# A change to a kernel

A Trainium2 kernel in raw Bass. Each change is traced through the code before it is run; then its result is given, and at the end why.

## The inputs

From the reference program:

~~~python
kernel_name = 'mk_vit_tower_d1_tok_img1024_r4_0c5a11'
~~~

The reference program's inputs, by name, type and shape:

~~~text
x: float32 [16, 3, 96, 96]
L0_tok_weight: float32 [256, 768]
L0_tok_class_token: float32 [1, 1, 256]
L0_tok_pos_embedding: float32 [1, 1, 256]
L0_attn_Wqkv: float32 [256, 768]
L0_attn_Wout: float32 [256, 256]
L0_attn_bout: float32 [256]
L0_ffn_w_q: float32 [256, 512]
L0_ffn_w_k: float32 [256, 512]
L0_ffn_w_gate: float32 [256, 64]
L0_ffn_value_experts: float32 [8, 8, 256, 64]
L0_ffn_output_experts: float32 [8, 8, 64, 256]
~~~

## The kernel

This version passes the check below. Parts that the changes do not touch are left out, as marked.

~~~python
from contextlib import ExitStack
import numpy as np
import concourse.bass as bass
from concourse import mybir
from concourse.alu_op_type import AluOpType as ALU
ACT = mybir.ActivationFunctionType
AX = mybir.AxisListType.X
F32 = mybir.dt.float32
F32R = mybir.dt.float32r
BF16 = mybir.dt.bfloat16
U8 = mybir.dt.uint8
P = 128
B, CH, IMG, PATCH = 16, 3, 96, 16
SIDE = IMG // PATCH
NPATCH = SIDE * SIDE
S = NPATCH + 1
SE = S + S % 2
D = 256
KC = D // P
DIN = PATCH * PATCH * CH
DC = DIN // P
T = B * S
GI = 3
G = -(-B // GI)
R = GI * S
RL = -(-R // 16) * 16
TP = G * R
NT = -(-T // P)
HALF = T // 2
QH = B // 2 * SE
NH1, DH1 = 16, 16
NW = 3
PAIRS = NH1 // 2
JP = 4
RT = 2
JS = JP // RT
BI = 4
NB = B // BI
UN = KC * BI
NH2, DH2, NE = 8, 64, 8
C2 = NH2 // 2
QR = DH2 + S
OEU = 4
NOU = C2 * NE // OEU
MEU = 2
NMU = C2 * NE // MEU
NMR = 4
TI = [range(t * P // S, (min((t + 1) * P, T) - 1) // S + 1) for t in range(NT)]
TI_MAX = max(len(i) for i in TI)
TROWS = [min(P, T - t * P) for t in range(NT)]
ROUND = 12582912.0
Q_EPS = 1e-5
BIG = 3.0e38
_C = {}
# ... lines 55 to 59 left out
NCONST = _w
def shape_constants():
    c = np.zeros((P, NCONST), np.float32)
    def put(name, a):
        c[:a.shape[0], _C[name][0]:_C[name][0] + a.shape[1]] = a
# ... lines 65 to 81 left out
    put("rank", np.tile(np.arange(NE, 0, -1, dtype=np.float32), (P, 1)))
# ... lines 83 to 88 left out
def bcast(ap, axis, n):
    v = ap.unsqueeze(axis)
    shape = list(v.shape)
    shape[axis] = n
    return v.to_broadcast(shape)
def vit_block(nc, x, tokw, vecs, consts, wqkv, wout, w2, ve, oe, mask_rows, gate_rows, out):
    with ExitStack() as ctx:
        def sem(name):
            return ctx.enter_context(nc.semaphore(name))
        def sbuf(stack, name, shape, dt=F32, side="left"):
            return stack.enter_context(nc.sbuf_tensor(name, shape, dt, side=side))
        cst = sbuf(ctx, "cst", [P, NCONST])
# ... lines 101 to 107 left out
        w2hi = sbuf(w2s, "w2hi", [P, KC, W2C], F32R, "right")
        w2lo = sbuf(w2s, "w2lo", [P, KC, W2C], F32R, "right")
        NVR = 2
# ... lines 111 to 133 left out
        NQB = 3
        qb = sbuf(tok, "qb", [R, NQB, DIN], BF16)
        NQT = 4
# ... lines 137 to 157 left out
        rden = sbuf(proj, "rden", [P, UN * S], F32, "right")
        yT = sbuf(proj, "yT", [P, KC, TP], F32, "right")
        ed = sbuf(proj, "ed", [QR, RT, KC, BI, JS, S], F32, "right")
        en = sbuf(proj, "en", [QR, 2, 2, RT, KC, 2, JS, S], F32, "right")
        proj.close()
        first.close()
        last = ctx
        v2 = sbuf(last, "v2", [P, NT, NH2, DH2])
        x2hi = sbuf(ctx, "x2hi", [P, KC, TP], F32R)
        x2lo = sbuf(ctx, "x2lo", [P, KC, TP], F32R)
        h1T = sbuf(last, "h1T", [P, KC, TP])
        ez = sbuf(last, "ez", [P, NT, NH2 * NE])
        gate = sbuf(last, "gate", [P, NT, NH2, NE])
        gtop = sbuf(last, "gtop", [P, NT, NH2])
        geq = sbuf(last, "geq", [P, 2, NH2, NE])
        grk = sbuf(last, "grk", [P, 2, NH2])
        onehot = sbuf(last, "onehot", [P, NT, NH2, NE], U8)
        gm = sbuf(last, "gm", [P, NT, NH2, NE])
        gtopT = sbuf(last, "gtopT", [NH2, T])
        maskT = sbuf(last, "maskT", [NH2 * NE, T], BF16)
        gateb = sbuf(last, "gateb", [P, C2, T])
        sc = sbuf(last, "sc", [QR, 2, C2 * GI, S])
        pe2 = sbuf(last, "pe2", [QR, 2, C2 * GI, S])
        mx2 = sbuf(last, "mx2", [QR, 2, C2 * GI])
        sm2 = sbuf(last, "sm2", [QR, 2, C2 * GI])
        rs2 = sbuf(last, "rs2", [QR, 2, C2 * GI])
        prob = sbuf(last, "prob", [QR, C2, T])
        ptb = sbuf(last, "ptb", [P, NT, NH2, TI_MAX, S])
        qk = ExitStack()
        q2 = sbuf(qk, "q2", [P, C2, T])
        k2 = sbuf(qk, "k2", [P, C2, T])
        qk.close()
        yo = sbuf(last, "yo", [P, KC, 2, HALF])
        NOR, NOE = 4, 2
        def oe_units(name, n, dt):
            return [sbuf(last, f"{name}{u}", [P, OEU, D], dt) for u in n]
# ... lines 194 to 199 left out
        RAW = [0] + [(u - 1) % 2 for u in range(1, NOU)]
        w2s.close()
        NGR = 3
        ot = sbuf(last, "ot", [P, T], F32, "right")
        oT = sbuf(last, "oT", [P, 2, 2, T], F32R, "right")
        gx = sbuf(last, "gx", [P, NGR, 2, 2, HALF], F32R, "right")
        ps = ctx.enter_context(nc.psum_tensor("ps", [P, 8, 512], F32))
        x_in = [sem(f"x_in{g}") for g in range(G)]
        tokw_in, ident_in, const_in, vec_in, wqkv_in, w2_in, wout_in = (
            sem(n) for n in ("tokw_in", "ident_in", "const_in", "vec_in", "wqkv_in", "w2_in", "wout_in"))
        ve_in = [sem(f"ve_in{e}") for e in range(NVR)]
        oe_in = [sem(f"oe_in{e}") for e in range(NOR)]
        mask_out, gate_out, gateb_in = sem("mask_out"), sem("gate_out"), sem("gateb_in")
        mask_in = [sem(f"mask_in{w}") for w in range(NMR)]
        out_done = sem("out_done")
        names = """pool_setup ident_ready bias_ps bias_sb wabs tot_ps wscale clip_t tern_pre tern_ready sq_done msq_ready rrms_ready
            qpar dqs_ready amaxed yround_ready qb_ready qT_ps proj_ps h0_ready lnv_ready rstd_ready xhat_ready x1T_ps x1hi_ready
            x1lo_ready apart_zero keys_zero vblk_zero wqhi_ready wqlo_ready w2hi_ready w2lo_ready act_read rope_t proj1_ps qT2_sb
            s_ps exp_ready ahead_ready pv_ps den_ps rden_ready yT_ready yT_pad op_ps h0b_ready h1_ready x2T_ps x2hi_ready
            x2lo_ready qk2_ps qk2_ready gate_ps ez_ready gchain gm_ready gmT_ps gtopT_ready maskT_ready
            s2_ps sc_ready sub_ready e2_ready schain sc_zero rs_ready p2_ready pt_ps pv0_ps g0_ready pv2_ps ot_ready glo_ready ptb_ready vehi_ready velo_ready ve_ps sel0_ready sel_ready
            v2_ready oT_hi oThi_ready oTlo_ready g_ready main_ps oehi_ready oelo_ready acc_done out_ready qchain lnchain""".split()
        sm = {n: sem(n) for n in names}
        def cols(name, rows=P):
            a, b = _C[name]
            return cst[0:rows, a:b]
        def images(g):
            return min(GI, B - g * GI)
        def split3(pe, o, lhi, llo, rhi, rlo, start, stop):
            pe.matmul(o, llo, rhi, start=start, stop=False)
            pe.matmul(o, lhi, rlo, start=False, stop=False)
            return pe.matmul(o, lhi, rhi, start=False, stop=stop)
        NVI = 4
        NV = B // NVI
        def qk_set(hf, c):
            return [("qk", hf, c, kind) for kind in range(2)]
        PJ = qk_set(0, 0) + qk_set(0, 1) + [("v", m, 0, 0) for m in range(NV // 2)] + qk_set(1, 0)
        PJ += [("v", m, 0, 0) for m in range(NV // 2, NV)] + qk_set(1, 1)
        NPJ, NEARLY = len(PJ), KC * 2
        PJB = [0, 1] + [2, 3] + [4, 5] + [6, 7] + [4, 5] + [6, 7]
        PJPREV = [max([m for m in range(n) if PJB[m] == PJB[n]], default=-1) for n in range(NPJ)]
        RSTEPS = 8
        READS = [2, 3, 0, 1, *range(NEARLY, NPJ)]
        def unit(b, kind):
            return 2 * b + (kind if b else 1 - kind)
        def act_reads(n):
            return max(READS.index(m) for m in range(n + 1)) + 1
        def rope_reads(n):
            return RSTEPS * (len([j for j in PJ[:n] if j[0] == "qk"]) // 2) + 2
        QK2 = [(hf, c, kind) for hf in range(2) for c in range(C2) for kind in "kq"]
        PV_AT = 1
        PVB = [4 + 2 * ((c - 1) % 2) for c in range(C2)]
        EARLY = 2
        FRONT = EARLY * R
        QKT = [slice(0, FRONT), slice(FRONT, T)]
        NQ2 = 2 * C2
        QKB = [(7, 0, 1)[n % 3] for n in range(NQ2)] + [4 + n % 4 for n in range(NQ2)]
        OPB = [(7, 0), (7, D), (4, 0), (4, D), (6, 0), (6, D)]
        OP_AFTER = [2, 2, 3, 3, NB, NB]
        DENB = [5, 7, 5, 5]
        D_ORDER = [("pv", NB - 1), ("den", NB - 1), ("out", 2), ("out", 3), ("turn", 0), ("turn", 1), ("out", 4),
                   ("qk", 0), ("qk", 1), ("out", 5), ("qk", 2), ("qk", 3), ("turn", 2), ("turn", 3), ("qk", 4), ("qk", 5),
                   ("qk", 6), ("qk", 7), ("gate", 0), ("turn", 4), ("gate", 1), ("turn", 5),
                   ("gate", 2), ("gate", 3), ("qk", 8), ("qk", 9), ("gate", 4)]
        D_ORDER += [("qk", n) for n in range(10, 2 * NQ2)]
        GATES = [range(t, min(t + 2, NT)) for t in range(0, NT, 2)]
        LAST = (NE - 1) * NT
        JOBS = [(e, t, 0, NH2) for e in range(NE - 1) for t in range(NT)]
        JOBS += [(NE - 1, t, k, k + NH2 // 2) for k in (0, NH2 // 2) for t in range(NT)]
        NJ = len(JOBS)
        JBANK = [4 + n % 4 for n in range(NJ)]
        JPREV = [max([m for m in range(n) if JBANK[m] == JBANK[n]], default=-1) for n in range(NJ)]
        OE_EARLY = [NT * (NVR + 1) + 3, NT * (NVR + 2) + 3, LAST - 1]
        SOFT = [NT - 1 + NT * g for g in range(G)]
        LAG_MAX, LAG_SUM, LAG_TURN = 1, 4, 8
        TILE_G = [TI[t][-1] // GI for t in range(NT)]
        def soft_at(n, lag):
            return [g for g in range(G) if SOFT[g] + lag == n]
        def turn_at(n):
            return [t for t in range(NT) if SOFT[TILE_G[t]] + LAG_TURN == n]
        def groups_of(t):
            return -(-min((t + 1) * P, T) // R)
        START = [("turn", 0), ("turn", 1), ("total", 0), ("bias", 0), ("warm", 8), ("embed", 0), ("turn", 2), ("turn", 3), ("embed", 1),
                 ("turn", 4), ("embed", 2), ("turn", 5), ("x", 0), ("embed", 3), ("x", 1), ("embed", 4), ("x", 2),
                 ("embed", 5), ("x", 3), ("job", 0), ("x", 4), ("job", 1), ("x", 5), ("job", 2), ("job", 3)]
        NSTART = len([w for w in START if w[0] == "job"])
        block = ctx.enter_context(nc.Block())
        @block.sync
        def _(sp):
            def x_load(g):
                sp.dma_start(xp[:, g, :], x[g]).then_inc(x_in[g], 16)
            x_load(0)
            sp.dma_start(cst[:, 0:P], consts[:, 0:P]).then_inc(ident_in, 16)
            x_load(1)
            sp.dma_start(tw[:], tokw).then_inc(tokw_in, 16)
            x_load(2)
            x_load(3)
            sp.dma_start(cst[:, P:], consts[:, P:]).then_inc(const_in, 16)
            sp.dma_start(vrow[:], vecs).then_inc(vec_in, 16)
            x_load(4)
# ... lines 300 to 305 left out
            def ve_load(e):
                sp.wait_ge(sm["vehi_ready"], e - NVR + 1)
                sp.wait_ge(sm["velo_ready"], e - NVR + 1)
                sp.dma_start(veraw[:, e % NVR], ve[e]).then_inc(ve_in[e % NVR], 16)
            def oe_load(u):
                before = [v for v in range(u) if RAW[v] == RAW[u]]
                if before:
                    sp.wait_ge(sm["oehi_ready"], before[-1] + 1)
                    sp.wait_ge(sm["oelo_ready"], before[-1] + 1)
                sp.dma_start(oeraw[RAW[u]][:], oe[u]).then_inc(oe_in[u % NOR], 16)
            def mask_load(w):
                if w >= NMR:
                    sp.wait_ge(sm["glo_ready"], MEU * (w - NMR + 1))
                c, e = w * MEU // NE, w * MEU % NE
                for p_ in range(2):
                    r0 = (2 * c + p_) * NE + e
                    sp.dma_start(maskb[p_ * DH2:(p_ + 1) * DH2, w % NMR],
                                 bcast(mask_rows[r0:r0 + MEU], 0, DH2)).then_inc(mask_in[w % NMR], 16)
            ve_load(NVR)
            sp.wait_ge(sm["maskT_ready"], NT)
            sp.dma_start(mask_rows, maskT[:]).then_inc(mask_out, 16)
            sp.wait_ge(sm["gtopT_ready"], NT)
            sp.dma_start(gate_rows, gtopT[:]).then_inc(gate_out, 16)
            ve_load(NVR + 1)
# ... lines 330 to 356 left out
        def _(pool):
# ... lines 358 to 361 left out
            def qkv_lo(b):
                pool.wait_ge(sm["wqhi_ready"], b + 1)
                pool.tensor_tensor(wqlo[:, b], wqraw[:, b], wqhi[:, b].bitcast(F32),
                                   ALU.subtract).then_inc(sm["wqlo_ready"], 1)
            for g in range(G):
                pool.wait_ge(sm["sq_done"], g + 1)
                s_ = slice(g, g + 1)
                pool.tensor_scalar(msq[:, s_], ssq[:, s_], 1.0 / DIN, 1e-6, ALU.mult, ALU.add).then_inc(sm["msq_ready"], 1)
                pool.wait_ge(sm["msq_ready"], g + 1)
                pool.tensor_tensor(rrms[:, s_], msq[:, s_], half_neg[0:R, 0:1], ALU.pow).then_inc(sm["rrms_ready"], 1)
# ... lines 372 to 377 left out
            def w2_lo(n):
                pool.wait_ge(sm["w2hi_ready"], n + 1)
                part = slice(n % 2 * W2C // 2, (n % 2 + 1) * W2C // 2)
                pool.tensor_tensor(w2lo[:, n // 2, part], w2raw[:, n // 2, part], w2hi[:, n // 2, part].bitcast(F32),
                                   ALU.subtract).then_inc(sm["w2lo_ready"], 1)
            def rstd_of(which, g):
                pool.wait_ge(sm["lnv_ready"], which * G + g + 1)
                pool.tensor_tensor(rstd[:, which, g:g + 1], lnv[:, which, g:g + 1], half_neg[0:R, 0:1],
                                   ALU.pow).then_inc(sm["rstd_ready"], 1)
# ... lines 387 to 397 left out
            for g in range(G):
                pool.tensor_tensor(h[:, g], h[:, g], biasb[:, 1], ALU.add).then_inc(sm["h0b_ready"], 1)
            def ve_lo(e):
                if e >= NVR:
                    pool.wait_ge(sm["ve_ps"], NT * (e - NVR + 1))
                pool.wait_ge(sm["vehi_ready"], e + 1)
                pool.tensor_tensor(velo[:, e % NVR], veraw[:, e % NVR], vehi[:, e % NVR].bitcast(F32),
                                   ALU.subtract).then_inc(sm["velo_ready"], 1)
            for g in range(EARLY):
                rstd_of(1, g)
            pool.wait_ge(sm["xhat_ready"], G + EARLY)
            ve_lo(0)
            for g in range(EARLY, G):
                rstd_of(1, g)
            pool.wait_ge(sm["x2lo_ready"], G)
            ve_lo(1)
            def less_max(g):
                k, n = g % 2, C2 * images(g)
                pool.wait_ge(sm["sc_ready"], g + 1)
                pool.tensor_tensor(sc[:, k, 0:n], sc[:, k, 0:n], bcast(mx2[:, k, 0:n], 2, S),
                                   ALU.subtract).then_inc(sm["sub_ready"], 1)
            def probabilities(g):
                k, ni = g % 2, images(g)
                n = C2 * ni
                pool.wait_ge(sm["rs_ready"], g + 1)
                pool.tensor_tensor(prob[:, :, g * R:g * R + ni * S].rearrange("p c (i s) -> p c i s", s=S),
                                   pe2[:, k, 0:n].rearrange("p (c i) s -> p c i s", c=C2),
                                   bcast(rs2[:, k, 0:n].rearrange("p (c i) -> p c i", c=C2), 3, S),
                                   ALU.mult).then_inc(sm["p2_ready"], 1)
            def oe_lo(u):
                pool.wait_ge(sm["oehi_ready"], u + 1)
                pool.tensor_tensor(oelo[u % NOR][:], oeraw[RAW[u]][:], oehi[u % NOR][:].bitcast(F32),
                                   ALU.subtract).then_inc(sm["oelo_ready"], 1)
# ... lines 431 to 446 left out
        def _(act):
            def square(g):
                act.wait_ge(x_in[g], 16)
                if g >= 2:
                    act.wait_ge(sm["sq_done"], g - 1)
                act.activation(sqjunk[:, g % 2], xp[0:R, g], ACT.Square,
                               accum_out=ssq[:, g:g + 1]).then_inc(sm["sq_done"], 1)
            def round_up(g):
                act.wait_ge(sm["qpar"], g + 1)
                act.activation(xp[0:R, g], xp[0:R, g], ACT.Copy, bias=ROUND,
                               scale=qsc[:, g:g + 1]).then_inc(sm["yround_ready"], 1)
            def quantised_T(g):
                act.wait_ge(sm["qT_ps"], g + 1)
                if g >= NQT:
                    act.wait_ge(sm["proj_ps"], g - NQT + 1)
                src = ps[:, g % 2, :].bitcast(BF16)[:, 0:DC * (R + 1)].rearrange("p (c t) -> p c t", c=DC)
                act.activation(qT[:, g % NQT, :, 0:R], src[:, :, 0:R], ACT.Copy).then_inc(sm["qT2_sb"], 1)
            def x1_hi(g):
                act.wait_ge(sm["x1T_ps"], g + 1)
                n = images(g)
                act.activation(x1hi[:, :, g * GI:g * GI + n, 0:S],
                               ps[:, 4 + g % 2, 0:KC * R].rearrange("p (c i s) -> p c i s", c=KC, s=S)[:, :, 0:n],
                               ACT.Copy).then_inc(sm["x1hi_ready"], 1)
            def wq_hi(b):
                act.wait_ge(wqkv_in, 16)
                act.activation(wqhi[:, b], wqraw[:, b], ACT.Copy).then_inc(sm["wqhi_ready"], 1)
            def w2_hi(n):
                part = slice(n % 2 * W2C // 2, (n % 2 + 1) * W2C // 2)
                act.wait_ge(w2_in, 16)
                act.activation(w2hi[:, n // 2, part], w2raw[:, n // 2, part], ACT.Copy).then_inc(sm["w2hi_ready"], 1)
            def proj_read(n):
                what, a, c, kind = PJ[n]
# ... lines 479 to 496 left out
            def bias_rows():
                act.wait_ge(sm["bias_ps"], 1)
                act.activation(biasb[:], ps[0:R, 7, :].rearrange("p (a d) -> p a d", a=2),
                               ACT.Copy).then_inc(sm["bias_sb"], 1)
# ... lines 501 to 531 left out
            def exps(b, kind):
# ... lines 533 to 536 left out
                for t in range(2):
# ... lines 538 to 541 left out
                    else:
                        src = src.rearrange("p r (c x) -> p r c x", c=KC)
                        dst = ed[:, :, :, 2 * t:2 * t + 2].rearrange("p r c i j s -> p r c (i j s)")
                    act.activation(dst, src, ACT.Exp, scale=DH1 ** -0.5).then_inc(sm["exp_ready"], 1)
            for n in READS[:NPJ - 3]:
                if n == 0:
# ... lines 548 to 554 left out
            def ve_hi(e):
                act.wait_ge(ve_in[e % NVR], 16 * (e // NVR + 1))
                if e >= NVR:
                    act.wait_ge(sm["ve_ps"], NT * (e - NVR + 1))
                act.activation(vehi[:, e % NVR], veraw[:, e % NVR], ACT.Copy).then_inc(sm["vehi_ready"], 1)
            for b in range(NB):
                if b:
                    exps(b, 0)
                    exps(b, 1)
                if 1 <= b <= NVR:
                    ve_hi(b - 1)
            def x2_hi(g):
                act.wait_ge(sm["x2T_ps"], g + 1)
                src = ps[:, 2 + g % 2, 0:2 * KC * R].rearrange("p (a c t) -> p a c t", a=2, c=KC)
                act.activation(h1T[:, :, g * R:(g + 1) * R], src[:, 1], ACT.Copy)
                act.activation(x2hi[:, :, g * R:(g + 1) * R], src[:, 0], ACT.Copy).then_inc(sm["x2hi_ready"], 1)
            def exp_gate(t):
                act.wait_ge(sm["gate_ps"], t + 1)
                act.activation(ez[0:TROWS[t], t], ps[0:TROWS[t], t % 2, 0:NH2 * NE], ACT.Exp,
                               scale=-1.0).then_inc(sm["ez_ready"], 1)
            def qk2_evac(n):
                hf, c, kind = QK2[n]
                act.wait_ge(sm["qk2_ps"], n + 1)
                col = QKT[hf]
                src = ps[:, QKB[n], 0:col.stop - col.start]
                if kind == "k":
                    act.activation(k2[:, c, col], src, ACT.Copy).then_inc(sm["qk2_ready"], 1)
                else:
                    act.activation(q2[:, c, col], src, ACT.Copy, scale=DH2 ** -0.5).then_inc(sm["qk2_ready"], 1)
            for kind, n in D_ORDER:
                if kind == "turn":
                    x2_hi(n)
                elif kind == "gate":
                    exp_gate(n)
                elif kind == "qk":
                    qk2_evac(n)
            def first_expert(g):
                act.wait_ge(sm["ve_ps"], g + 1)
                act.activation(v2[0:TROWS[g], g].rearrange("p a b -> p (a b)"), ps[0:TROWS[g], 4 + g % 4, :],
                               ACT.Copy).then_inc(sm["sel0_ready"], 1)
            def exp2(g):
                act.wait_ge(sm["sub_ready"], g + 1)
                if g >= 2:
                    act.wait_ge(sm["p2_ready"], g - 1)
                n = C2 * images(g)
                act.activation(pe2[:, g % 2, 0:n], sc[:, g % 2, 0:n], ACT.Exp).then_inc(sm["e2_ready"], 1)
            def spread_p(t):
                m = TROWS[t]
                act.wait_ge(sm["pt_ps"], t + 1)
                src = ps[0:m, t % 2, :].rearrange("p (h s) -> p h s", h=NH2)[:, :, 0:S]
                for j in range(len(TI[t])):
                    ins = act.activation(ptb[0:m, t, :, j], src, ACT.Copy,
                                         scale=cols("blk", m)[:, t * TI_MAX + j:t * TI_MAX + j + 1])
                ins.then_inc(sm["ptb_ready"], 1)
            def oe_hi(u):
                act.wait_ge(oe_in[u % NOR], 16 * (u // NOR + 1))
                if u >= NOR:
                    act.wait_ge(sm["main_ps"], OEU * (u - NOR + 1))
                act.activation(oehi[u % NOR][:], oeraw[RAW[u]][:], ACT.Copy).then_inc(sm["oehi_ready"], 1)
# ... lines 614 to 625 left out
            def oT_hi(c):
                act.wait_ge(sm["ot_ready"], c)
                if c >= 2:
                    act.wait_ge(sm["glo_ready"], (c - 1) * NE)
                act.activation(oT[:, c % 2, 0], ot[:], ACT.Copy).then_inc(sm["oThi_ready"], 1)
# ... lines 631 to 635 left out
        def _(dve):
            count = {}
            def step(name, ins):
                count[name] = count.get(name, 0) + 1
                ins.then_inc(sm[name], 1)
                dve.wait_ge(sm[name], count[name])
            def absmax(g):
                dve.wait_ge(x_in[g], 16)
                dve.tensor_reduce(amax[:, g:g + 1], xp[0:R, g], AX, ALU.max,
                                  apply_absolute_value=True).then_inc(sm["amaxed"], 1)
            def quant_scales(groups):
                def each(op):
                    for g in groups:
                        op(slice(g, g + 1)).then_inc(sm["qchain"], 1)
                    count["qchain"] = count.get("qchain", 0) + len(groups)
                    dve.wait_ge(sm["qchain"], count["qchain"])
# ... lines 652 to 659 left out
            def quantised(g):
                dve.wait_ge(sm["yround_ready"], g + 1)
                if g >= NQB:
                    dve.wait_ge(sm["qT_ps"], g - NQB + 1)
                dve.tensor_scalar(qb[:, g % NQB], xp[0:R, g], ROUND, 127.0, ALU.subtract,
                                  ALU.min).then_inc(sm["qb_ready"], 1)
            def ln_stats(which, g):
                step("lnchain", dve.bn_stats(stat6[:, which], h[:, g]))
                step("lnchain", dve.bn_aggr(mv[:, which, g], stat6[:, which]))
                dve.tensor_scalar(lnv[:, which, g:g + 1], mv[:, which, g, 1:2], 1e-5, None,
                                  ALU.add).then_inc(sm["lnv_ready"], 1)
            def ln_apply(which, g):
                n = which * G + g
                dve.wait_ge(sm["rstd_ready"], n + 1)
                if g >= 2:
                    dve.wait_ge(sm["x2T_ps" if which else "x1T_ps"], g - 1)
                dve.tensor_scalar(xhat[:, g % 2], h[:, g], mv[:, which, g, 0:1], rstd[:, which, g:g + 1],
                                  ALU.subtract, ALU.mult).then_inc(sm["xhat_ready"], 1)
            def embed(g):
                dve.wait_ge(sm["proj_ps"], g + 1)
                if g == 0:
                    dve.wait_ge(sm["bias_sb"], 1)
                    dve.wait_ge(sm["dqs_ready"], 1)
                elif g == 5:
                    dve.wait_ge(sm["dqs_ready"], 2)
                step("h0_ready", dve.scalar_tensor_tensor(
                    out=h[:, g], in0=ps[0:R, 2 + g % 2, 0:D], scalar=dqs[:, g:g + 1], in1=biasb[:, 0],
                    op0=ALU.mult, op1=ALU.add))
                ln_stats(0, g)
            def x1_lo(g):
                dve.wait_ge(sm["x1hi_ready"], g + 1)
                n = images(g)
                hi, lo = (x[:, :, g * GI:g * GI + n, 0:S] for x in (x1hi, x1lo))
                dve.tensor_tensor(lo, ps[:, 4 + g % 2, 0:KC * R].rearrange("p (c i s) -> p c i s", c=KC, s=S)[:, :, 0:n],
                                  hi.bitcast(F32), ALU.subtract).then_inc(sm["x1lo_ready"], 1)
            def ahead():
                dve.tensor_copy(ahead_bf[:], bcast(cols("ahead"), 1, 2 * KC * JS)).then_inc(sm["ahead_ready"], 1)
            def ahead_keys():
                dve.memset(keys_bf[:], 0.0).then_inc(sm["ahead_ready"], 1)
                dve.wait_ge(sm["ahead_ready"], 1)
                for r in range(RT):
                    rows = slice(r * P // RT, r * P // RT + S)
                    dve.tensor_copy(keys_bf[rows, :, 0:S],
                                    bcast(cols("ident")[rows, rows], 1, 2)).then_inc(sm["ahead_ready"], 1)
# ... lines 704 to 717 left out
            step("clip_t", dve.tensor_scalar(tw[:], tw[:], small[:, 2:3], 1.0, ALU.mult, ALU.min))
            dve.tensor_scalar(tw[:], tw[:], -1.0, ROUND, ALU.max, ALU.add).then_inc(sm["tern_pre"], 1)
            absmax(4)
            quant_scales([2, 3, 4])
            step("wscale", dve.tensor_scalar(small[:, 3:4], small[:, 1:2], 1.0 / 127.0, None, ALU.mult))
            dve.tensor_scalar(dqs[:, 0:5], amc[:, 0:5], small[0:R, 3:4], None, ALU.mult).then_inc(sm["dqs_ready"], 1)
            quantised(2)
            absmax(5)
            quantised(3)
            quant_scales([5])
            dve.tensor_scalar(dqs[:, 5:G], amc[:, 5:G], small[0:R, 3:4], None, ALU.mult).then_inc(sm["dqs_ready"], 1)
            embed(0)
            quantised(4)
# ... lines 731 to 751 left out
                def by_image(a):
                    return a.rearrange("p k (i s) -> p k i s", s=SE)[:, :, :, 0:S]
                def many(ins):
                    ins.then_inc(sm["rope_t"], 1)
                    count["rope_t"] = count.get("rope_t", 0) + 1
# ... lines 757 to 781 left out
            def denominators(b):
                if b:
                    dve.wait_ge(sm["yT_ready"], b)
                dve.wait_ge(sm["den_ps"], b + 1)
                dve.reciprocal(rden[:], ps[:, DENB[b], 0:UN * S]).then_inc(sm["rden_ready"], 1)
            def normalise(b):
                dve.wait_ge(sm["rden_ready"], b + 1)
                dve.wait_ge(sm["pv_ps"], b + 1)
                dve.tensor_tensor(yT[:, :, b * BI * S:(b + 1) * BI * S],
                                  ps[:, 4 + 2 * (b % 2), 0:UN * S].rearrange("p (c t) -> p c t", c=KC),
                                  rden[:].rearrange("p (c t) -> p c t", c=KC), ALU.mult).then_inc(sm["yT_ready"], 1)
# ... lines 793 to 798 left out
            def residual(g):
                dve.wait_ge(sm["op_ps"], g // 2 * 2 + 2)
                dve.wait_ge(sm["h0b_ready"], g + 1)
                step("h1_ready", dve.tensor_tensor(
                    h[:, g], h[:, g], ps[0:R, OPB[g][0], OPB[g][1]:OPB[g][1] + D], ALU.add))
                ln_stats(1, g)
            def x2_lo(g):
                dve.wait_ge(sm["x2hi_ready"], g + 1)
                tc = slice(g * R, (g + 1) * R)
                dve.tensor_tensor(x2lo[:, :, tc], ps[:, 2 + g % 2, 0:KC * R].rearrange("p (c t) -> p c t", c=KC),
                                  x2hi[:, :, tc].bitcast(F32), ALU.subtract).then_inc(sm["x2lo_ready"], 1)
            residual(0)
            residual(1)
# ... lines 812 to 819 left out
            ln_apply(1, 2)
            ln_apply(1, 3)
            residual(4)
            x2_lo(2)
            x2_lo(3)
            residual(5)
            ln_apply(1, 4)
            ln_apply(1, 5)
            x2_lo(4)
            x2_lo(5)
            def gates(tiles):
                m, n, w = TROWS[tiles[0]], len(tiles), slice(tiles[0], tiles[-1] + 1)
                dve.wait_ge(sm["ez_ready"], tiles[-1] + 1)
                def heads(a):
                    return a.rearrange("p t h e -> p (t h) e")
                z, gt, eq, hot = ez[0:m, w], heads(gate[0:m, w]), heads(geq[0:m, 0:n]), heads(onehot[0:m, w])
                top, first = gtop[0:m, w].rearrange("p t h -> p (t h)"), grk[0:m, 0:n].rearrange("p t h -> p (t h)")
                step("gchain", dve.tensor_scalar(z, z, 1.0, None, ALU.add))
                step("gchain", dve.reciprocal(gt.rearrange("p a b -> p (a b)"), z.rearrange("p t x -> p (t x)")))
                step("gchain", dve.tensor_reduce(top, gt, AX, ALU.max))
                step("gchain", dve.tensor_tensor(eq, gt, bcast(top, 2, NE), ALU.is_equal))
                step("gchain", dve.tensor_tensor(eq, eq, bcast(cols("rank", m), 1, n * NH2), ALU.mult))
                step("gchain", dve.tensor_reduce(first, eq, AX, ALU.max))
                step("gchain", dve.tensor_tensor(hot, eq, bcast(first, 2, NE), ALU.is_equal))
                dve.tensor_tensor(heads(gm[0:m, w]), hot, gt, ALU.mult).then_inc(sm["gm_ready"], 1)
            def row_max(g):
                k, n = g % 2, C2 * images(g)
                dve.wait_ge(sm["s2_ps"], g + 1)
                if g >= 2:
                    dve.wait_ge(sm["e2_ready"], g - 1)
                for p_ in range(2):
                    rows = slice(DH2 * p_, DH2 * p_ + S)
                    src = ps[rows, 2 + p_, 0:n * S].rearrange("p (u s) -> p u s", s=S)
                    step("schain", dve.tensor_tensor(sc[rows, k, 0:n], src, bcast(cols("cbias")[rows], 1, n), ALU.add))
                dve.tensor_reduce(mx2[:, k, 0:n], sc[:, k, 0:n], AX, ALU.max).then_inc(sm["sc_ready"], 1)
            def row_sum(g):
                k, n = g % 2, C2 * images(g)
                dve.wait_ge(sm["e2_ready"], g + 1)
                if g >= 2:
                    dve.wait_ge(sm["p2_ready"], g - 1)
                step("schain", dve.tensor_reduce(sm2[:, k, 0:n], pe2[:, k, 0:n], AX, ALU.add))
                dve.reciprocal(rs2[:, k, 0:n], sm2[:, k, 0:n]).then_inc(sm["rs_ready"], 1)
            def gate_halves(t):
                dve.wait_ge(sm["gmT_ps"], t + 1)
                tc, m = slice(t * P, t * P + TROWS[t]), TROWS[t]
                dve.tensor_copy(gtopT[:, tc], ps[0:NH2, t % 2, P:P + m]).then_inc(sm["gtopT_ready"], 1)
                dve.tensor_scalar(maskT[:, tc], ps[0:NH2 * NE, t % 2, 0:m], 0.0, None,
                                  ALU.is_gt).then_inc(sm["maskT_ready"], 1)
            def select(n):
                e, t, h0, h1 = JOBS[n]
                dve.wait_ge(sm["ve_ps"], n + 1)
                if e == 1:
                    dve.wait_ge(sm["sel0_ready"], t + 1)
                else:
                    dve.wait_ge(sm["sel_ready"], n - 2 * NT + 1)
                m = TROWS[t]
                dve.copy_predicated(v2[0:m, t, h0:h1], bcast(onehot[0:m, t, h0:h1, e], 2, DH2),
                                    ps[0:m, JBANK[n], 0:(h1 - h0) * DH2].rearrange("p (a b) -> p a b", b=DH2)).then_inc(
                    sm["sel_ready"], 1)
# ... lines 879 to 904 left out
            def oe_lo(u):
                dve.wait_ge(sm["oehi_ready"], u + 1)
                if u >= NOR:
                    dve.wait_ge(sm["main_ps"], OEU * (u - NOR + 1))
                dve.tensor_tensor(oelo[u % NOR][:], oeraw[RAW[u]][:], oehi[u % NOR][:].bitcast(F32),
                                  ALU.subtract).then_inc(sm["oelo_ready"], 1)
            def by_half(a):
                return a.rearrange("p (a t) -> p a t", a=2)
# ... lines 913 to 934 left out
            for m in range(KC):
                for hf in range(2):
                    dve.wait_ge(sm["acc_done"], 2 * m + hf + 1)
                    dve.tensor_tensor(yo[:, m, hf], ps[:, 2 * m + hf, 0:HALF], h1T[:, m, hf * HALF:(hf + 1) * HALF],
                                      ALU.add).then_inc(sm["out_ready"], 1)
        @block.tensor
        def _(pe):
            def bias_job():
                pe.wait_ge(const_in, 16)
                pe.wait_ge(vec_in, 16)
                for a in range(2):
                    ins = pe.matmul(ps[0:R, 7, a * D:(a + 1) * D], cols("rowsel", 3)[:, a * R:(a + 1) * R], vrow[:],
                                    start=True, stop=True)
                ins.then_inc(sm["bias_ps"], 1)
            def total_job():
                pe.wait_ge(sm["pool_setup"], 2)
                pe.wait_ge(sm["wabs"], 1)
                pe.matmul(ps[:, 6, 0:1], ones[:], small[:, 0:1], start=True, stop=True).then_inc(sm["tot_ps"], 1)
            def qT_there(g):
                pe.wait_ge(sm["qT2_sb"], g + 1)
            def turn_q(g):
                pe.wait_ge(sm["qb_ready"], g + 1)
                if g == 0:
                    pe.wait_ge(sm["ident_ready"], 1)
                if g >= 2:
                    qT_there(g - 2)
                dst = ps[:, g % 2, :].bitcast(BF16)
                for c in range(DC):
                    ins = pe.transpose(dst[:, c * (R + 1):c * (R + 1) + R], qb[:, g % NQB, c * P:(c + 1) * P],
                                       ident_bf[0:R, 0:R])
                ins.then_inc(sm["qT_ps"], 1)
            def embed(g):
                qT_there(g)
                if g == 0:
                    pe.wait_ge(sm["tern_ready"], 1)
                if g >= 2:
                    pe.wait_ge(sm["h0_ready"], g - 1)
                for c in range(DC):
                    ins = pe.matmul(ps[0:R, 2 + g % 2, 0:D], qT[:, g % NQT, c, 0:R], tern[:, c * D:(c + 1) * D],
                                    start=(c == 0), stop=(c == DC - 1))
                ins.then_inc(sm["proj_ps"], 1)
            def turn_x(g):
                pe.wait_ge(sm["xhat_ready"], g + 1)
                if g >= 2:
                    pe.wait_ge(sm["x1lo_ready"], g - 1)
                for c in range(KC):
                    ins = pe.transpose(ps[:, 4 + g % 2, c * R:(c + 1) * R], xhat[:, g % 2, c * P:(c + 1) * P],
                                       cst[0:R, 0:R])
                ins.then_inc(sm["x1T_ps"], 1)
            def bank_free(m):
                pe.wait_ge(sm["act_read"], act_reads(m))
                if PJ[m][0] == "qk":
                    pe.wait_ge(sm["rope_t"], rope_reads(m))
            def proj_job(n):
                what, a, c, kind = PJ[n]
                pe.wait_ge(sm["x1lo_ready"], GI if n < NEARLY else G)
                pe.wait_ge(sm["wqlo_ready"], kind + 1 if what == "qk" else NW)
                if PJPREV[n] >= 0:
                    bank_free(PJPREV[n])
# ... lines 994 to 1016 left out
            def keep_clock(n, bank):
                for _ in range(n):
                    pe.matmul(ps[:, bank, 0:P], cols("ident"), cols("ident"), start=True, stop=True)
# ... lines 1020 to 1036 left out
            def scores(b, kind):
                late = b * BI * 2 // B + 1
                u = unit(b, kind)
                if kind:
                    pe.wait_ge(sm["keys_zero"], 1)
                    pe.wait_ge(sm["act_read"], act_reads(PJ.index(("qk", late - 1, KC - 1, 1))))
                else:
                    pe.wait_ge(sm["keys_zero"], 2)
# ... lines 1045 to 1068 left out
            def attend(b):
                if b < 2:
                    bank_free(NPJ - 3 if b == 0 else NPJ - 1)
                if b >= 2:
                    pe.wait_ge(sm["yT_ready"], b - 1)
                for ii in range(BI):
                    if ii % 2 == 0:
                        pe.wait_ge(sm["exp_ready"], 2 * unit(b, 0) + ii // 2 + 1)
                    for c in range(KC):
                        u = c * BI + ii
                        for j in range(JP):
                            vv = vblk[:, b * BI + ii, c * JP + j].rearrange("p a b -> p (a b)")
                            ins = pe.matmul(ps[32 * j:32 * j + 32, 4 + 2 * (b % 2), u * S:(u + 1) * S], vv,
                                            en[:, b % 2, ii // 2, j // JS, c, ii % 2, j % JS], start=True, stop=True)
                ins.then_inc(sm["pv_ps"], 1)
            def denominators(b):
                if b == NB - 1:
                    pe.wait_ge(sm["rden_ready"], NB - 1)
                pe.wait_ge(sm["exp_ready"], 2 * unit(b, 1) + 2)
                if b < 2:
                    bank_free(NPJ - 3 if b == 0 else NPJ - 1)
                if b >= 2:
                    pe.wait_ge(sm["yT_ready"], b - 1)
                for j in range(JP):
                    ins = pe.matmul(ps[32 * j:32 * j + 32, DENB[b], 0:UN * S], cols("blk2", QR),
                                    ed[:, j // JS, :, :, j % JS], start=True, stop=True)
                ins.then_inc(sm["den_ps"], 1)
            def out_proj(g):
                if g == 0:
                    pe.wait_ge(wout_in, 16)
                elif g == G - 1:
                    pe.wait_ge(sm["yT_pad"], 1)
                pe.wait_ge(sm["yT_ready"], OP_AFTER[g])
                o, w = OPB[g]
                for k in range(KC):
                    ins = pe.matmul(ps[0:R, o, w:w + D], yT[:, k, g * R:(g + 1) * R], wo[:, k],
                                    start=(k == 0), stop=(k == KC - 1))
                ins.then_inc(sm["op_ps"], 1)
            def turn_x2(g):
                pe.wait_ge(sm["xhat_ready"], G + g + 1)
                if g >= 2:
                    pe.wait_ge(sm["x2lo_ready"], g - 1)
                else:
                    pe.wait_ge(sm["exp_ready"], 4 * NB)
                for a in range(2):
                    for c in range(KC):
                        src = (h[:, g] if a else xhat[:, g % 2])[:, c * P:(c + 1) * P]
                        o = (a * KC + c) * R
                        ins = pe.transpose(ps[:, 2 + g % 2, o:o + R], src, cst[0:R, 0:R])
                ins.then_inc(sm["x2T_ps"], 1)
            for b in range(NB):
# ... lines 1120 to 1126 left out
                scores(b, 0)
                if b == 1:
                    attend(0)
                else:
                    denominators(b - 1)
                if b == NB - 1:
                    for g in range(EARLY):
                        out_proj(g)
                scores(b, 1)
                if b < NB - 1:
                    attend(b)
            NQ = NH2 * DH2
            def gate_job(t):
                if t < 2:
                    pe.wait_ge(sm["qk2_ready"], max(n for n in range(NQ2) if QKB[n] == t) + 1)
                else:
                    pe.wait_ge(sm["ez_ready"], t - 1)
                pe.wait_ge(sm["x2lo_ready"], groups_of(t))
                tc = slice(t * P, t * P + TROWS[t])
                for k in range(KC):
                    ins = split3(pe, ps[0:TROWS[t], t % 2, 0:NH2 * NE], x2hi[:, k, tc], x2lo[:, k, tc],
                                 w2hi[:, k, 2 * NQ:], w2lo[:, k, 2 * NQ:], k == 0, k == KC - 1)
                ins.then_inc(sm["gate_ps"], 1)
            def qk2_job(n):
                hf, c, kind = QK2[n]
                before = [m for m in range(n) if QKB[m] == QKB[n]]
                if before:
                    pe.wait_ge(sm["qk2_ready"], before[-1] + 1)
                elif QKB[n] == 7:
                    pe.wait_ge(sm["h1_ready"], EARLY)
                elif QKB[n] < 2:
                    pe.wait_ge(sm["exp_ready"], 4 * NB)
                elif QKB[n] == 4:
                    pe.wait_ge(sm["h1_ready"], 2 * EARLY)
                elif QKB[n] == 5:
                    pe.wait_ge(sm["yT_ready"], NB)
                else:
                    pe.wait_ge(sm["h1_ready"], G)
                base = (NQ if kind == "k" else 0) + c * P
                tc = QKT[hf]
                pe.wait_ge(sm["x2lo_ready"], G if hf else EARLY)
                for k in range(KC):
                    ins = split3(pe, ps[:, QKB[n], 0:tc.stop - tc.start], w2hi[:, k, base:base + P], w2lo[:, k, base:base + P],
                                 x2hi[:, k, tc], x2lo[:, k, tc], k == 0, k == KC - 1)
                ins.then_inc(sm["qk2_ps"], 1)
            pe.wait_ge(sm["w2lo_ready"], 4)
            for kind, n in D_ORDER:
                if kind == "turn":
                    turn_x2(n)
                elif kind == "gate":
                    gate_job(n)
                elif kind == "out":
                    out_proj(n)
                elif kind == "pv":
                    attend(n)
                elif kind == "den":
                    denominators(n)
                else:
                    qk2_job(n)
            def value_job(n):
                e, t, h0, h1 = JOBS[n]
                before = JPREV[n]
                if before < 0:
                    pe.wait_ge(sm["qk2_ready"], 4 * C2 - 4 + n + 1)
                elif before < NT:
                    pe.wait_ge(sm["sel0_ready"], before + 1)
                else:
                    pe.wait_ge(sm["sel_ready"], before - NT + 1)
                if t == 0:
                    pe.wait_ge(sm["velo_ready"], e + 1)
                tc, f = slice(t * P, t * P + TROWS[t]), slice(h0 * DH2, h1 * DH2)
                for k in range(KC):
                    ins = split3(pe, ps[0:TROWS[t], JBANK[n], 0:(h1 - h0) * DH2], x2hi[:, k, tc], x2lo[:, k, tc],
                                 vehi[:, e % NVR, k, f], velo[:, e % NVR, k, f], k == 0, k == KC - 1)
                ins.then_inc(sm["ve_ps"], 1)
            def turn_gates(t):
                pe.wait_ge(sm["gm_ready"], t // 2 + 1)
                if t < 2:
                    pe.wait_ge(sm["ez_ready"], NT)
                else:
                    pe.wait_ge(sm["maskT_ready"], t - 1)
                m = TROWS[t]
                pe.transpose(ps[0:NH2 * NE, t % 2, 0:m], gm[0:m, t].rearrange("p a b -> p (a b)"), cst[0:m, 0:m])
                pe.transpose(ps[0:NH2, t % 2, P:P + m], gtop[0:m, t], cst[0:m, 0:m]).then_inc(sm["gmT_ps"], 1)
            def scores2(g):
                if g < 2:
                    pe.wait_ge(sm["x2lo_ready"], G)
                    pe.wait_ge(sm["qk2_ready"], 4 * C2)
                if g:
                    pe.wait_ge(sm["sc_ready"], g)
                ni = images(g)
                for c in range(C2):
                    for ii in range(ni):
                        i = g * GI + ii
                        tc = slice(i * S, (i + 1) * S)
                        u = c * ni + ii
                        for p_ in range(2):
                            rows = slice(DH2 * p_, DH2 * (p_ + 1))
                            ins = pe.matmul(ps[DH2 * p_:DH2 * p_ + S, 2 + p_, u * S:(u + 1) * S], q2[rows, c, tc], k2[rows, c, tc],
                                            start=True, stop=True)
                ins.then_inc(sm["s2_ps"], 1)
            def turn_p(t):
                pe.wait_ge(sm["p2_ready"], TILE_G[t] + 1)
                if t < 2:
                    pe.wait_ge(sm["maskT_ready"], NT)
                else:
                    pe.wait_ge(sm["ptb_ready"], t - 1)
                m = TROWS[t]
                for c in range(C2):
                    ins = pe.transpose(ps[0:m, t % 2, c * P:c * P + QR], prob[:, c, t * P:t * P + m],
                                       cst[0:QR, 0:QR])
                ins.then_inc(sm["pt_ps"], 1)
# ... lines 1239 to 1254 left out
            def pair_attention(c):
                o = PVB[c]
                if c < 3:
                    pe.wait_ge(sm["sel_ready"], max(m for m in range(NJ) if JBANK[m] in (o, o + 1)) - NT + 1)
                else:
                    pe.wait_ge(sm["ot_ready"], c - 2)
                pe.wait_ge(sm["v2_ready"], NT if c < C2 // 2 else 2 * NT)
                for t in range(NT):
                    ins = attend2(c, t, o)
                ins.then_inc(sm["pv2_ps"], 1)
            def product(k, m, hf):
                u = k // OEU
                col = slice(m * P, (m + 1) * P)
                return split3(pe, ps[:, 2 * m + hf, 0:HALF], oehi[u % NOR][:, k % OEU, col], oelo[u % NOR][:, k % OEU, col],
                              gx[:, k % NGR, 0, hf], gx[:, k % NGR, 1, hf], k == 0, k == C2 * NE - 1)
            def first_product(hf):
                def operands(m):
                    return ps[:, 2 * m + hf, 0:HALF], slice(m * P, (m + 1) * P)
# ... lines 1273 to 1319 left out
def kernel(**inputs):
# ... lines 1321 to 1346 left out
    args = [nc.dram_tensor(n, a.shape, F32, kind="ExternalInput").ap() for n, a in arrays.items()]
    out = nc.dram_tensor("out", [KC, P, 2, HALF], F32, kind="ExternalOutput").ap()
    mask_rows = nc.dram_tensor("mask_rows", [NH2 * NE, T], mybir.dt.bfloat16, kind="Internal").ap()
    gate_rows = nc.dram_tensor("gate_rows", [NH2, T], F32, kind="Internal").ap()
# ... lines 1351 to 1355 left out
~~~

## The check

Each version is built for the chip and then run in the instruction-level simulator with its race detector on. The run must end, and the outputs must be finite and agree with the reference within bounds. A version can fail by a data race, a semaphore race, a deadlock, NaN or inf, wrong values, a read of memory that it has not written, or a refusal by the build. The simulator fills memory that was never written with NaN and refuses most reads of bytes that still belong to an earlier tile.

## Change 1, to the kernel above

~~~diff
--- before.py
+++ after.py
@@ -167,6 +167,7 @@
         x2lo = sbuf(ctx, "x2lo", [P, KC, TP], F32R)
         h1T = sbuf(last, "h1T", [P, KC, TP])
         ez = sbuf(last, "ez", [P, NT, NH2 * NE])
+        ezT = sbuf(last, "ezT", [NH2 * NE, T])
         gate = sbuf(last, "gate", [P, NT, NH2, NE])
         gtop = sbuf(last, "gtop", [P, NT, NH2])
         geq = sbuf(last, "geq", [P, 2, NH2, NE])
@@ -216,7 +217,7 @@
             qpar dqs_ready amaxed yround_ready qb_ready qT_ps proj_ps h0_ready lnv_ready rstd_ready xhat_ready x1T_ps x1hi_ready
             x1lo_ready apart_zero keys_zero vblk_zero wqhi_ready wqlo_ready w2hi_ready w2lo_ready act_read rope_t proj1_ps qT2_sb
             s_ps exp_ready ahead_ready pv_ps den_ps rden_ready yT_ready yT_pad op_ps h0b_ready h1_ready x2T_ps x2hi_ready
-            x2lo_ready qk2_ps qk2_ready gate_ps ez_ready gchain gm_ready gmT_ps gtopT_ready maskT_ready
+            x2lo_ready qk2_ps qk2_ready gate_ps ezT_ready ez_ps gchain gm_ready gmT_ps gtopT_ready maskT_ready
             s2_ps sc_ready sub_ready e2_ready schain sc_zero rs_ready p2_ready pt_ps pv0_ps g0_ready pv2_ps ot_ready glo_ready ptb_ready vehi_ready velo_ready ve_ps sel0_ready sel_ready
             v2_ready oT_hi oThi_ready oTlo_ready g_ready main_ps oehi_ready oelo_ready acc_done out_ready qchain lnchain""".split()
         sm = {n: sem(n) for n in names}
@@ -257,12 +258,12 @@
         OPB = [(7, 0), (7, D), (4, 0), (4, D), (6, 0), (6, D)]
         OP_AFTER = [2, 2, 3, 3, NB, NB]
         DENB = [5, 7, 5, 5]
+        GATES = [range(t, min(t + 2, NT)) for t in range(0, NT, 2)]
         D_ORDER = [("pv", NB - 1), ("den", NB - 1), ("out", 2), ("out", 3), ("turn", 0), ("turn", 1), ("out", 4),
                    ("qk", 0), ("qk", 1), ("out", 5), ("qk", 2), ("qk", 3), ("turn", 2), ("turn", 3), ("qk", 4), ("qk", 5),
-                   ("qk", 6), ("qk", 7), ("gate", 0), ("turn", 4), ("gate", 1), ("turn", 5),
-                   ("gate", 2), ("gate", 3), ("qk", 8), ("qk", 9), ("gate", 4)]
-        D_ORDER += [("qk", n) for n in range(10, 2 * NQ2)]
-        GATES = [range(t, min(t + 2, NT)) for t in range(0, NT, 2)]
+                   ("qk", 6), ("qk", 7), ("gate", 0), ("turn", 4), ("turn", 5),
+                   ("qk", 8), ("qk", 9), ("gate", 1), ("qk", 10), ("ez", 0), ("ez", 1), ("ez", 2)]
+        D_ORDER += [("qk", n) for n in range(11, 2 * NQ2)]
         LAST = (NE - 1) * NT
         JOBS = [(e, t, 0, NH2) for e in range(NE - 1) for t in range(NT)]
         JOBS += [(NE - 1, t, k, k + NH2 // 2) for k in (0, NH2 // 2) for t in range(NT)]
@@ -568,10 +569,11 @@
                 src = ps[:, 2 + g % 2, 0:2 * KC * R].rearrange("p (a c t) -> p a c t", a=2, c=KC)
                 act.activation(h1T[:, :, g * R:(g + 1) * R], src[:, 1], ACT.Copy)
                 act.activation(x2hi[:, :, g * R:(g + 1) * R], src[:, 0], ACT.Copy).then_inc(sm["x2hi_ready"], 1)
-            def exp_gate(t):
-                act.wait_ge(sm["gate_ps"], t + 1)
-                act.activation(ez[0:TROWS[t], t], ps[0:TROWS[t], t % 2, 0:NH2 * NE], ACT.Exp,
-                               scale=-1.0).then_inc(sm["ez_ready"], 1)
+            def exp_gate(hf):
+                act.wait_ge(sm["gate_ps"], hf + 1)
+                tc = QKT[hf]
+                act.activation(ezT[:, tc], ps[0:NH2 * NE, hf, 0:tc.stop - tc.start], ACT.Exp,
+                               scale=-1.0).then_inc(sm["ezT_ready"], 1)
             def qk2_evac(n):
                 hf, c, kind = QK2[n]
                 act.wait_ge(sm["qk2_ps"], n + 1)
@@ -829,12 +831,13 @@
             x2_lo(5)
             def gates(tiles):
                 m, n, w = TROWS[tiles[0]], len(tiles), slice(tiles[0], tiles[-1] + 1)
-                dve.wait_ge(sm["ez_ready"], tiles[-1] + 1)
+                dve.wait_ge(sm["ez_ps"], tiles[-1] + 1)
                 def heads(a):
                     return a.rearrange("p t h e -> p (t h) e")
                 z, gt, eq, hot = ez[0:m, w], heads(gate[0:m, w]), heads(geq[0:m, 0:n]), heads(onehot[0:m, w])
                 top, first = gtop[0:m, w].rearrange("p t h -> p (t h)"), grk[0:m, 0:n].rearrange("p t h -> p (t h)")
-                step("gchain", dve.tensor_scalar(z, z, 1.0, None, ALU.add))
+                src = ps[0:m, 2, tiles[0] * NH2 * NE:(tiles[-1] + 1) * NH2 * NE].rearrange("p (t x) -> p t x", t=n)
+                step("gchain", dve.tensor_scalar(z, src, 1.0, None, ALU.add))
                 step("gchain", dve.reciprocal(gt.rearrange("p a b -> p (a b)"), z.rearrange("p t x -> p (t x)")))
                 step("gchain", dve.tensor_reduce(top, gt, AX, ALU.max))
                 step("gchain", dve.tensor_tensor(eq, gt, bcast(top, 2, NE), ALU.is_equal))
@@ -1136,17 +1139,21 @@
                 if b < NB - 1:
                     attend(b)
             NQ = NH2 * DH2
-            def gate_job(t):
-                if t < 2:
-                    pe.wait_ge(sm["qk2_ready"], max(n for n in range(NQ2) if QKB[n] == t) + 1)
-                else:
-                    pe.wait_ge(sm["ez_ready"], t - 1)
-                pe.wait_ge(sm["x2lo_ready"], groups_of(t))
-                tc = slice(t * P, t * P + TROWS[t])
+            def gate_job(hf):
+                pe.wait_ge(sm["qk2_ready"], max(n for n in range(NQ2) if QKB[n] == hf) + 1)
+                pe.wait_ge(sm["x2lo_ready"], G if hf else EARLY)
+                tc = QKT[hf]
                 for k in range(KC):
-                    ins = split3(pe, ps[0:TROWS[t], t % 2, 0:NH2 * NE], x2hi[:, k, tc], x2lo[:, k, tc],
-                                 w2hi[:, k, 2 * NQ:], w2lo[:, k, 2 * NQ:], k == 0, k == KC - 1)
+                    ins = split3(pe, ps[0:NH2 * NE, hf, 0:tc.stop - tc.start], w2hi[:, k, 2 * NQ:], w2lo[:, k, 2 * NQ:],
+                                 x2hi[:, k, tc], x2lo[:, k, tc], k == 0, k == KC - 1)
                 ins.then_inc(sm["gate_ps"], 1)
+            def turn_ez(tiles):
+                pe.wait_ge(sm["ezT_ready"], 1 if tiles[-1] * P + TROWS[tiles[-1]] <= FRONT else 2)
+                pe.wait_ge(sm["x2lo_ready"], G)
+                for t in tiles:
+                    ins = pe.transpose(ps[0:TROWS[t], 2, t * NH2 * NE:(t + 1) * NH2 * NE], ezT[:, t * P:t * P + TROWS[t]],
+                                       cst[0:NH2 * NE, 0:NH2 * NE])
+                ins.then_inc(sm["ez_ps"], len(tiles))
             def qk2_job(n):
                 hf, c, kind = QK2[n]
                 before = [m for m in range(n) if QKB[m] == QKB[n]]
@@ -1175,6 +1182,8 @@
                     turn_x2(n)
                 elif kind == "gate":
                     gate_job(n)
+                elif kind == "ez":
+                    turn_ez(GATES[n])
                 elif kind == "out":
                     out_proj(n)
                 elif kind == "pv":
@@ -1202,7 +1211,7 @@
             def turn_gates(t):
                 pe.wait_ge(sm["gm_ready"], t // 2 + 1)
                 if t < 2:
-                    pe.wait_ge(sm["ez_ready"], NT)
+                    pe.wait_ge(sm["ezT_ready"], 2)
                 else:
                     pe.wait_ge(sm["maskT_ready"], t - 1)
                 m = TROWS[t]
~~~

### Trace

1. Hunks in order.
 - `ezT` is a new SBUF tensor, [64, 592] fp32 (2368 bytes per partition), on the left side after `ez`.
 - `ez_ready` is replaced by `ezT_ready` and `ez_ps`.
 - `GATES` moves up. `D_ORDER` now has gate 0 and 1 and ez 0, 1, 2, with ez after qk 10.
 - `exp_gate(hf)` reads PSUM bank `hf`, rows 0:64, and writes `ezT`.
 - `gates` waits on `ez_ps` and reads `ps[0:m, 2, ...]` in place of `ez`.
 - `gate_job(hf)` swaps operands and has new waits. `turn_ez` is new and writes bank 2.
 - PE dispatch gains "ez".
 - `turn_gates` waits `ezT_ready >= 2`.

2. Constants: S=37, T=592, R=111, G=6, FRONT=222. `QKT` is 0:222 and 222:592, with widths 222 and 370. NT=5 and TROWS = 128,128,128,128,80. `GATES` is [0,1], [2,3], [4]. `QKB` is 7,0,1,7,0,1,7,0 for n=0..7, then 4,5,6,7,4,5,6,7.

3. `gate_job`: is the product right and legal? `split3(pe, ps[0:NH2 * NE, hf, ...], w2hi[:, k, 2 * NQ:], w2lo..., x2hi[:, k, tc], x2lo...)` has a stationary operand of 64 columns and a moving operand of 222 or 370. The result is experts by tokens, at most 370 fp32, inside one bank. The dtypes are the F32R that `qk2_job` uses in the same positions. The three partial products pair lo·hi, hi·lo and hi·hi, so the value is the former one transposed.

4. Are banks 0 and 1 free? Gate 0 waits `qk2_ready` for max n with QKB 0, which is 7, so 8. Gate 1 waits for n=5, so 6. `qk2_evac` increments in `D_ORDER`, which lists qk 0..7 before gate 0, so these counts mean those evacuations completed. `x2lo_ready` is 2 for gate 0 and 6 for gate 1, covering columns 0:222 and 222:592. Closed.

5. Does the new order deadlock? ACT walks the same list as PE. `ez` needs `ezT_ready >= 2`: for tiles [0,1] the end is 256, above 222, so 2, and the later groups also give 2. ACT reaches gate 1 after qk 8 and 9, whose matmuls precede it on PE; gate 1 needs `x2lo_ready >= 6`, fed by turn 5, earlier in the list. No cycle appears in the printed lines.

6. `exp_gate` writes columns 0:222 and then 222:592 of `ezT`, 64 rows, so all of 592 is written before the first transpose. Each transpose has in [64, m], identity `cst[0:64, 0:64]` and out [m, 64] fp32, matching the input dtype. Tile 4 writes columns 256:320 of bank 2, rows 0:80. The DVE source for [2,3] is columns 128:256 with m=128, and for [4] columns 256:320 with m=80. Shapes agree with `z`.

7. Is bank 2 free when `turn_ez(0)` starts? Its last former user is group 4 (`2 + g % 2`). ACT reads it in `x2_hi(4)` and DVE in `x2_lo(4)`, which waits `x2hi_ready`. `pe.wait_ge(sm["x2lo_ready"], G)` covers both.

8. What orders readers of bank 2 against the following transposes? PE runs ez 0, ez 1, ez 2 consecutively in `D_ORDER`. ez 0 ends with `then_inc(sm["ez_ps"], 2)`. DVE `gates([0,1])` waits `ez_ps >= tiles[-1] + 1`, which is 2, then runs `dve.tensor_scalar(z, src, ...)` on bank 2, columns 0:128, all 128 partitions. The ez 1 waits are `ezT_ready >= 2` and `x2lo_ready >= 6`, both already met. So PE writes bank 2, columns 128:256, all quadrants, with nothing holding it behind the DVE read.

9. Do disjoint columns save it? The Trainium skill's PSUM page states that a TensorE write and a VectorE read in one bank and quadrant collide even at disjoint columns, that hardware does not arbitrate, and that guarding must be by bank and quadrant. Tiles 0 and 2 share all four quadrants of bank 2. The same holds between `gates([2,3])`, which passes at `ez_ps >= 4`, and ez 2's write to rows 0:80. The older code shows the contrary discipline: `residual` waits `op_ps` for `g // 2 * 2 + 2`, both halves of a bank. Here the wait is per group. This is a conflict with no ordering edge.

10. Next user of bank 2: `scores2(0)` writes banks 2 and 3, columns from 0, with waits `x2lo_ready >= 6` and `qk2_ready >= 16`. Neither depends on DVE having read `ez` from bank 2; formerly bank 2 was finished at `x2lo_ready`. Only an earlier `turn_gates` on PE, through `gm_ready`, could order it. The placement lines are left out, so this remains a second possible race on the very same bytes.

11. `turn_gates` writes banks 0 and 1. `ezT_ready >= 2` means ACT finished both reads there. Closed.

12. Increment of 2 on `ez_ps`: one PE producer and in-order completion give 2, 4, 5, matching the waits 2, 4, 5. The skill describes compute increments of 1; whether the builder refuses 2 is not shown. The added SBUF shifts later left tensors by 2368 bytes; the total cannot be formed from the printed lines.

13. Weighing: values, shapes and waits for banks 0 and 1 hold. The first fault met is step 8: PE's transposes of tiles 2 and 3 into bank 2 beside DVE's read of tiles 0 and 1 there, unordered on every schedule. Step 10 is a later candidate of the same class. The forecast is a PSUM bank conflict reported as a data race. The remaining doubt is whether the detector works by bank or by bytes, and the increment of 2.

Verdict before the run: it fails with a data race (chance of passing: 23 in 100).

### Result

The version failed with a data race.

~~~text
PsumBankConflict: PSUM bank conflict (core 0): DVE READ(ps) and the earlier PE WRITE(ps) both use PSUM bank 2, partitions 0-31, and nothing orders them: the earlier instruction is PE instruction #598 and engine DVE is only synchronized with PE instructions through #595.
Prior Instruction I-2139 :  PE Matmult wait:S[x2lo_ready]>=6 out=[dt.float32@ps_set+1280:[[4096, 80], [1, 64]]] in=[dt.float32@cst_set:[[569, 64], [1, 64]], dt.float32@ezT_set+512:[[592, 64], [1, 80]]] start_tensor_calc=True stop_tensor_calc=True is_transpose=True tile_size=(64, 128) tile_position=(0, 0)  update:S[ez_ps]++1
Current Instruction I-967 : DVE TensorScalarPtr wait:S[ez_ps]>=2 out=[dt.float32@ez_set:[[320, 128], [1, 128]]] in=[dt.float32@ps_set+1024:[[4096, 128], [1, 128]], 1] op0=AluOpType.add reverse0=False op1=AluOpType.bypass reverse1=False apply_transpose=False is_tensor_scalar_addr=False is_scalar_tensor_tensor=False is_tensor_tensor_scan=False negate_second_output=False  update:S[gchain]++1
~~~

## Trying a fix

Steps 8 and 9 found this: PE #598, tile 4's transpose at `ps`+1280, against the DVE read at +1024, released by `ez_ps` >= 2. A repair needs reads behind `ez_ps` >= `NT`, and step 10's edge before `scores2(0)`; reading all three groups in the first `gates` call lets `gm_ready` >= 1 supply it.

~~~diff
--- before.py
+++ after.py
@@ -832,11 +832,14 @@
             def gates(tiles):
                 m, n, w = TROWS[tiles[0]], len(tiles), slice(tiles[0], tiles[-1] + 1)
-                dve.wait_ge(sm["ez_ps"], tiles[-1] + 1)
+                dve.wait_ge(sm["ez_ps"], NT)
                 def heads(a):
                     return a.rearrange("p t h e -> p (t h) e")
                 z, gt, eq, hot = ez[0:m, w], heads(gate[0:m, w]), heads(geq[0:m, 0:n]), heads(onehot[0:m, w])
                 top, first = gtop[0:m, w].rearrange("p t h -> p (t h)"), grk[0:m, 0:n].rearrange("p t h -> p (t h)")
-                src = ps[0:m, 2, tiles[0] * NH2 * NE:(tiles[-1] + 1) * NH2 * NE].rearrange("p (t x) -> p t x", t=n)
-                step("gchain", dve.tensor_scalar(z, src, 1.0, None, ALU.add))
+                if tiles[0] == 0:
+                    for part in GATES:
+                        r, a, b = TROWS[part[0]], part[0], part[-1] + 1
+                        src = ps[0:r, 2, a * NH2 * NE:b * NH2 * NE].rearrange("p (t x) -> p t x", t=len(part))
+                        step("gchain", dve.tensor_scalar(ez[0:r, a:b], src, 1.0, None, ALU.add))
                 step("gchain", dve.reciprocal(gt.rearrange("p a b -> p (a b)"), z.rearrange("p t x -> p (t x)")))
                 step("gchain", dve.tensor_reduce(top, gt, AX, ALU.max))
@@ -1222,4 +1225,5 @@
                     pe.wait_ge(sm["x2lo_ready"], G)
                     pe.wait_ge(sm["qk2_ready"], 4 * C2)
+                    pe.wait_ge(sm["gm_ready"], 1)
                 if g:
                     pe.wait_ge(sm["sc_ready"], g)
~~~

The increments of `ez_ps` sum to 5, so every transpose into bank 2 finishes before DVE reads it. `gm_ready` >= 1 follows all three reads, so `scores2` can no longer overwrite them. The new risk is a deadlock if the left-out DVE order wants `s2_ps` before the first `gates` call; that is unlikely, since `select` of the second expert needs `onehot`. A left-out writer of bank 2, such as a `keep_clock` call, is the remaining doubt. Chance of passing: 82 in 100.

The patched version passed the check.

The pass confirms that a wait for `NT`, a count of five reached by three increments, closes the bank conflict; the patched version was not run on a chip. It gives up starting the first group's gate work before the last transposes. The text before the patch says that a repair "needs" the wait for `NT` and step 10's edge. The first is one repair among others: holding each later group's transposes behind the DVE read of the group before would order the same pairs. The second is a guess at left-out placement: no run showed that edge missing, and no run tested the moved reads or the `gm_ready` wait alone. Whether they add more order than needed rests on that placement.

## Why change 1 failed

The Trainium skill's PSUM page decides: a TensorE write and a VectorE read need ordering by bank and quadrant, even at disjoint columns. On a chip, by that page, an overlap raises `PSUM_COLLISION` and corrupts the read; whether these two overlap in time was not run. Before the change DVE read `ez` from SBUF, and `gate_job` waited `ez_ready >= t - 1` before reusing a bank.

The trace in hindsight. Steps 8 and 9 decided it. Step 8 paired the read with ez 1, where the message names ez 2's write; both lack the same edge.

Two doubts of steps 12 and 13 are settled. Between two engines in PSUM the detector works by bank and quadrant (the message names bank 2, partitions 0-31), not by bytes, since the two column ranges are disjoint. The build took the increment of 2, since the run reached the conflict.

Step 10's candidate, `scores2(0)` writing bank 2, rested on left-out placement. The patched version adds an edge there through `gm_ready`, but the failing run stopped before it could show whether one was missing; an earlier `turn_gates(4)`, which waits `gm_ready >= 3`, would already supply it. Step 10's "only" is too strong: a late enough `value_job` before `scores2(0)` could supply it too, through `sel_ready` and a `select` that follows the three reads on DVE. Step 3's operand width rests on the left-out `W2C`; the patched version's pass bears it out.

To carry over. When one engine writes a PSUM bank in pieces and another engine reads it in pieces, check that every write and read that share a quadrant of that bank are ordered, in one direction or the other, even where their columns are disjoint.
